# A change to a kernel

A Trainium2 kernel in raw Bass. Each change is traced through the code before it is run; then its result is given, and at the end why.

## The inputs

From the reference program:

~~~python
kernel_name = 'mk_seq_postln_d2_jaxref_r8_2f73bf'
~~~

The reference program's inputs, by name, type and shape:

~~~text
L0_attn_x: float32 [4, 1024, 128]
L0_attn_w_qkv: float32 [128, 384]
L0_attn_b_qkv: float32 [384]
L0_attn_w_proj: float32 [128, 128]
L0_attn_b_proj: float32 [128]
L0_ffn_Wr: float32 [128, 8]
L0_ffn_br: float32 [8]
L0_ffn_W1: float32 [8, 128, 512]
L0_ffn_b1: float32 [8, 512]
L0_ffn_W2: float32 [8, 512, 128]
L0_ffn_b2: float32 [8, 128]
L1_attn_Wq: float32 [128, 128]
L1_attn_bq: float32 [128]
L1_attn_Wk: float32 [128, 128]
L1_attn_bk: float32 [128]
L1_attn_Wv: float32 [128, 128]
L1_attn_bv: float32 [128]
L1_attn_Wo: float32 [128, 128]
L1_attn_bo: float32 [128]
L1_ffn_router_w: float32 [32, 128]
L1_ffn_router_bias: float32 [32]
L1_ffn_gate_w: float32 [32, 128, 128]
L1_ffn_up_w: float32 [32, 128, 128]
L1_ffn_down_w: float32 [32, 128, 128]
L1_ffn_sgate_w: float32 [512, 128]
L1_ffn_sup_w: float32 [512, 128]
L1_ffn_sdown_w: float32 [128, 512]
~~~

## The kernel

This version passes the check below. Parts that the changes do not touch are left out, as marked.

~~~python
import numpy as np
from collections import deque, namedtuple
from contextlib import ExitStack
import concourse.bass as bass
from concourse import mybir
fp32 = mybir.dt.float32
bf16 = mybir.dt.bfloat16
i32 = mybir.dt.int32
u32 = mybir.dt.uint32
ALU = mybir.AluOpType
ACT = mybir.ActivationFunctionType
AX = mybir.AxisListType
P = 128
BATCH, SEQ, C = 4, 1024, 128
# ... lines 15 to 17 left out
HALF = 512
HEADS, HD = 16, 8
# ... lines 20 to 30 left out
GH = 4
# ... lines 32 to 43 left out
    def __init__(self, engine, sem, base=0):
        self.engine, self.sem, self.base, self.count = engine, sem, base, 0
# ... lines 46 to 50 left out
    def __init__(self, engine, sem, count=0):
        self.engine, self.sem, self.count = engine, sem, count
# ... lines 53 to 127 left out
def emit_norm_vector(dve, G, order, i, y, stats, mv, var_eps, rstd, out_tile):
    emit_norm_moments(dve, G, order, y, stats, mv, var_eps)
    return emit_norm_scale(dve, G, i, y, mv, rstd, out_tile)
def emit_norm_moments(dve, G, order, y, stats, mv, var_eps):
# ... lines 132 to 134 left out
    dve.memset(var_eps[:, 0:1], 0.0)
# ... lines 136 to 138 left out
    dve.tensor_scalar(var_eps[:], mv[:, :, 1], EPS, None, ALU.add).then_inc(G.var_ready, 1)
# ... lines 140 to 146 left out
def emit_norm_pool(pool, G, i, var_eps, rstd):
    pool.wait_ge(G.var_ready, i + 1)
    pool.tensor_tensor(rstd[:], var_eps[:], G.minus_half[:, 0:TB], ALU.pow).then_inc(G.rstd_ready, 1)
def stage_linear_attention(nc, G, I, R):
# ... lines 151 to 154 left out
    with ExitStack() as ctx:
# ... lines 156 to 170 left out
        var_eps, rstd = M.sb("var_eps", [P, TB]), M.sb("rstd", [P, TB])
# ... lines 172 to 176 left out
        kv_taken, q_taken = M.sem("kv_taken"), M.sem("q_taken")
        qexp_done, kexp_done, qT_done, k_done = M.sem("qexp_done"), M.sem("kexp_done"), M.sem("qT_done"), M.sem("k_done")
        sums_done, heads_done, out_done = M.sem("sums_done"), M.sem("heads_done"), M.sem("out_done")
# ... lines 180 to 183 left out
        logits_psum, logits_done, x_kept = M.sem("logits_psum"), M.sem("logits_done"), M.sem("x_kept")
# ... lines 185 to 191 left out
            with engine.Fori(1, BATCH - 1) as i:
                back(i, True, True)
            back(BATCH - 1, True, False)
            last(BATCH - 1)
        with nc.Block() as block:
            @block.sync
            def _(sp):
                sp.dma_start(xT[:], I["xT"][:, 0:SEQ]).then_inc(xT_here, 16)
                sp.dma_start(w_qkv[:], I["w_qkv"]).then_inc(weights, 16)
                sp.dma_start(bq[:], I["b_q_col"]).then_inc(weights, 16)
                sp.dma_start(bkv[:], I["b_kv"].to_broadcast([P, KV])).then_inc(weights, 16)
                sp.dma_start(head_mask[:], I["c_head_mask"]).then_inc(more_weights, 16)
                sp.dma_start(w_proj[:], I["w_proj"]).then_inc(more_weights, 16)
                sp.dma_start(bproj[:], I["b_proj"].to_broadcast([P, C])).then_inc(more_weights, 16)
                sp.dma_start(w_r[:], I["Wr"]).then_inc(more_weights, 16)
                sp.dma_start(b_r[:], I["br"].to_broadcast([P, E0])).then_inc(more_weights, 16)
                for b in range(BATCH):
                    sp.dma_start(G.x_rows[:, b * TB:(b + 1) * TB, :],
                                 I["x"][b * SEQ:(b + 1) * SEQ, :].rearrange("(t p) c -> p t c", p=P)).then_inc(x_here, 16)
                def load_xT(i):
                    sp.wait_ge(kv_done, i * 4)
                    sp.dma_start(xT[:], I["xT"][:, bass.ds(i * SEQ, SEQ)]).then_inc(xT_here, 16)
                def keep(i):
                    sp.wait_ge(norm_done, i + 1)
                    sp.dma_start(G.x_rows[:, tiles(i), :], x_new[:]).then_inc(x_kept, 16)
                    sp.dma_start(G.x_dram[bass.ds(i * SEQ, SEQ), :].rearrange("(t p) c -> p t c", p=P),
                                 x_new[:]).then_inc(x_kept, 16)
                load_xT(1)
                with sp.Fori(0, BATCH - 2) as i:
                    load_xT(i + 2)
                    keep(i)
                for i in (BATCH - 2, BATCH - 1):
                    keep(i)
                sp.wait_ge(x_kept, BATCH * 32)
            @block.tensor
            def _(pe):
                pe.wait_ge(weights, 3 * 16)
                def front(i):
                    pe.wait_ge(xT_here, i * 16 + 16)
                    for c in range(2):
                        wait_past(pe, qexp_done, i * 2)
                        wait_past(pe, q_taken, i * 2)
                        pe.matmul(B[4 + c][:], w_qkv[:, 0:C], xT[:, c * HALF:(c + 1) * HALF],
                                  start=True, stop=True).then_inc(q_done, 1)
                    for t in range(TB):
                        if t % 2 == 0:
                            b = t // 2
                            if b < 2:
                                wait_past(pe, kv_taken, i * 4)
                                wait_past(pe, heads_done, i * 2)
                            else:
                                pe.wait_ge(kv_taken, i * 4 + b - 1)
                        mm = pe.matmul(B[6 + b % 2][:, (t % 2) * KV:(t % 2 + 1) * KV], xT[:, t * P:(t + 1) * P],
                                       w_qkv[:, C:3 * C], start=(t % 2 == 0), stop=True, skip_group_check=True)
                        if t % 2:
                            mm.then_inc(kv_done, 1)
                def sums(i):
                    pe.wait_ge(k_done, i + 1)
                    for t in range(TB):
                        mm = pe.matmul(B[6][:, 0:C + 1], kv[:, t, 0:C], kv[:, t, C:KV + 1],
                                       start=(t == 0), stop=(t == TB - 1))
                    mm.then_inc(sums_done, 1)
                def turn(rows, psum_done):
                    for t in range(TB):
                        mm = pe.transpose(B[TURNED[t // 4]][:, (t % 4) * P:(t % 4 + 1) * P], rows[:, t, :], G.ident[:])
                        if t % 4 == 3:
                            mm.then_inc(psum_done, 1)
                def logits(i):
                    for t in range(TB):
                        if t % 4 == 0:
                            pe.wait_ge(xT_copied, i * 2 + t // 4 + 1)
                        mm = pe.matmul(B[7][:, t * E0:(t + 1) * E0], xT_new[:, t * P:(t + 1) * P], w_r[:],
                                       start=(t == 0), stop=True, skip_group_check=True)
                    mm.then_inc(logits_psum, 1)
                def back(i, before, more):
                    pe.wait_ge(heads_done, i * 2 + 2)
                    pe.wait_ge(qT_done, i * 2 + 2)
                    for t in range(TB):
                        at = (t % PER_BANK) * OUT
                        mm = pe.matmul(B[t // PER_BANK][:, at:at + OUT], qT[:, t * P:(t + 1) * P], kv_heads[:],
                                       start=(at == 0), stop=True, skip_group_check=True)
                    mm.then_inc(out_done, 1)
                    if more:
                        front(i + 1)
                    pe.wait_ge(att_done, i + 1)
                    turn(att, attT_psum)
                    for t in range(TB):
                        if t % 4 == 0:
                            pe.wait_ge(attT_done, i * 2 + t // 4 + 1)
                        mm = pe.matmul(B[1 + t // 4][:, (t % 4) * C:(t % 4 + 1) * C], attT[:, t * P:(t + 1) * P],
# ... lines 282 to 296 stand in the diff
                    sums(i)
                    pe.wait_ge(more_weights, 5 * 16)
                def last(i):
                    pe.wait_ge(norm_done, i + 1)
                    pe.wait_ge(logits_done, i)
                    turn(x_new, xT_psum)
                    logits(i)
                rounds(pe, first, back, last)
            @block.scalar
            def _(act):
                act.wait_ge(weights, 3 * 16)
                act.wait_ge(biases_set, 3)
                def front(i):
                    for c in range(2):
                        act.wait_ge(q_taken, i * 2 + c + 1)
                        wait_past(act, qT_done, i * 2)
                        act.activation(q_exp[:, c * HALF:(c + 1) * HALF], B[4 + c][:], ACT.Exp,
                                       bias=bq[:]).then_inc(qexp_done, 1)
                    act.wait_ge(kv_taken, i * 4 + 4)
                    wait_past(act, k_done, i)
                    act.activation(k_exp[:], kv[:, :, 0:C], ACT.Exp, bias=less_one[:]).then_inc(kexp_done, 1)
                def back(i, before, more):
                    if more:
                        front(i + 1)
                    for c in range(2):
                        act.wait_ge(attT_psum, i * 2 + c + 1)
                        wait_past(act, y_done, i * 2)
                        act.activation(attT[:, c * HALF:(c + 1) * HALF], B[TURNED[c]][:], ACT.Copy).then_inc(attT_done, 1)
                    if before:
                        last(i - 1)
                    if not more:
                        emit_exp(act, R, 0)
                    scale(i)
                def scale(i):
                    act.wait_ge(shift_ready, i + 1)
                    wait_past(act, x_kept, i * 32)
                    wait_past(act, xT_psum, i * 2)
                    for t in range(TB):
                        done = act.activation(x_new[:, t, :], y[:, t, :], ACT.Identity, bias=shift[:, t:t + 1],
                                              scale=rstd[:, t:t + 1])
                    done.then_inc(norm_done, 1)
                def last(i):
                    for c in range(2):
                        act.wait_ge(xT_psum, i * 2 + c + 1)
                        act.activation(xT_new[:, c * HALF:(c + 1) * HALF], B[TURNED[c]][:], ACT.Copy).then_inc(xT_copied, 1)
                rounds(act, front, back, last)
            @block.gpsimd
            def _(pool):
                pool.memset(kv[:, :, KV:KV + 1], 1.0).then_inc(ones_set, 1)
                pool.wait_ge(more_weights, 5 * 16)
                pool.wait_ge(x_here, BATCH * 16)
                for i in range(BATCH):
                    pool.tensor_tensor(G.x_rows[:, tiles(i), :], G.x_rows[:, tiles(i), :],
                                       bproj[:, None, :].to_broadcast([P, TB, C]), ALU.add).then_inc(xb_done, 1)
                @repeat(pool, BATCH)
                def _(i):
                    wait_past(pool, norm_done, i)
                    emit_norm_pool(pool, G, NORMED + i, var_eps, rstd)
                    pool.wait_ge(G.rstd_ready, NORMED + i + 1)
                    pool.tensor_tensor(shift[:], less_mean[:], rstd[:], ALU.mult).then_inc(shift_ready, 1)
            @block.vector
            def _(dve):
                dve.memset(less_one[:], -1.0).then_inc(biases_set, 1)
                dve.wait_ge(weights, 3 * 16)
                dve.tensor_scalar(bq_more[:], bq[:], 1.0, None, ALU.add).then_inc(biases_set, 1)
                dve.tensor_scalar(bkv[:, 0:C], bkv[:, 0:C], 1.0, None, ALU.add).then_inc(biases_set, 1)
                dve.wait_ge(biases_set, 3)
                dve.wait_ge(ones_set, 1)
                def front(i):
                    for c in range(2):
                        dve.wait_ge(q_done, i * 2 + c + 1)
                        dve.tensor_scalar(qT[:, c * HALF:(c + 1) * HALF], B[4 + c][:], bq_more[:], None,
                                          ALU.add).then_inc(q_taken, 1)
                    for b in range(4):
                        dve.wait_ge(kv_done, i * 4 + b + 1)
                        dve.tensor_tensor(kv[:, 2 * b:2 * b + 2, 0:KV],
                                          B[6 + b % 2][:].rearrange("p (t n) -> p t n", t=2),
                                          bkv[:, None, :].to_broadcast([P, 2, KV]), ALU.add).then_inc(kv_taken, 1)
                    dve.wait_ge(kv_taken, i * 4 + 4)
                    for c in range(2):
                        dve.wait_ge(qexp_done, i * 2 + c + 1)
                        dve.wait_ge(q_taken, i * 2 + c + 1)
                        s = slice(c * HALF, (c + 1) * HALF)
                        dve.scalar_tensor_tensor(out=qT[:, s], in0=q_exp[:, s], scalar=1.0, in1=qT[:, s],
                                                 op0=ALU.min, op1=ALU.max).then_inc(qT_done, 1)
                    dve.wait_ge(kexp_done, i + 1)
                    dve.scalar_tensor_tensor(out=kv[:, :, 0:C], in0=k_exp[:], scalar=1.0, in1=kv[:, :, 0:C],
                                             op0=ALU.min, op1=ALU.max).then_inc(k_done, 1)
                def heads(i):
                    dve.wait_ge(sums_done, i + 1)
                    dve.tensor_tensor(kv_heads[:, 0:C], B[6][:, 0:C], head_mask[:, 0:C], ALU.mult).then_inc(heads_done, 1)
                    dve.tensor_scalar(kv_heads[:, C:OUT], head_mask[:, C:OUT], B[6][:, C:C + 1], None,
                                      ALU.mult).then_inc(heads_done, 1)
                def last(i):
                    dve.wait_ge(logits_psum, i + 1)
                    dve.tensor_tensor(G.logits0[:, tiles(i), :],
                                      B[7][:, 0:TB * E0].rearrange("p (t e) -> p t e", e=E0),
                                      b_r[:, None, :].to_broadcast([P, TB, E0]), ALU.add).then_inc(logits_done, 1)
                def early_choice():
                    order = Order(dve, R.vec)
                    dve.wait_ge(logits_done, BATCH - 1)
                    emit_softmax_topk(dve, order, R, G.logits0, 0)
                    R.vec_count = order.count
                def back(i, before, more):
                    order = Order(dve, G.steps, i * STEPS_A)
                    dve.wait_ge(out_done, i + 1)
                    outs = [(b, b * PER_BANK, min(PER_BANK, TB - b * PER_BANK)) for b in range(3)]
                    view = lambda b, n: B[b][:, 0:n * OUT].rearrange("p (t o) -> p t o", o=OUT)
                    for b, t, n in outs:
                        done = dve.tensor_scalar(den[:, t:t + n, :], view(b, n)[:, :, C:OUT], 1e-8, None, ALU.add)
                    order.done(done)
                    order.done(dve.reciprocal(den[:], den[:]))
                    wait_past(dve, attT_psum, i * 2)
                    for b, t, n in outs:
                        done = dve.tensor_tensor(att[:, t:t + n, :].rearrange("p t (h e) -> p t h e", h=HEADS),
                                                 view(b, n)[:, :, 0:C].rearrange("p t (h e) -> p t h e", h=HEADS),
                                                 den[:, t:t + n, :, None].to_broadcast([P, n, HEADS, HD]), ALU.mult)
                    done.then_inc(att_done, 1)
                    if more:
                        front(i + 1)
                    dve.wait_ge(xb_done, BATCH)
                    wait_past(dve, norm_done, i)
                    for c in range(2):
# ... lines 420 to 425 stand in the diff
                    order.done(done)
                    wait_past(dve, shift_ready, i)
                    dve.memset(var_eps[:, 0:1], 0.0)
                    for t in range(TB):
                        done = dve.bn_aggr(mv[:, t, :], stats[:, t, :])
                    order.done(done)
                    dve.tensor_scalar(less_mean[:], mv[:, :, 0], -1.0, None, ALU.mult)
# ... lines 433 to 441 stand in the diff
                    front(i)
                    dve.wait_ge(more_weights, 5 * 16)
                    heads(i)
                rounds(dve, first, back, last)
class Router:
    PARTS = (0, TILES - TB), (TILES - TB, TILES)
    def __init__(self, M, G, experts, chosen, name):
        self.E, self.K, self.G = experts, chosen, G
        self.cols = TILES * experts
        self.prob = M.sb(name + "_prob", [P, TILES, experts])
        self.top = M.sb(name + "_top", [P, TILES, 8])
        self.top_at = M.sb(name + "_top_at", [P, TILES, 8], u32)
        self.top_at_f = M.sb(name + "_top_at_f", [P, TILES, chosen], bf16)
        self.total = M.sb(name + "_total", [P, TILES])
        self.onehot = M.sb(name + "_onehot", [P, chosen, TILES, experts], bf16)
        self.member = M.sb(name + "_member", [P, TILES, experts], bf16)
        self.mask = M.sb(name + "_mask", [P, TILES, experts], bf16)
        self.position = M.sb(name + "_position", [P, TILES, experts])
        self.by_expert = M.sb(name + "_by_expert", [P, experts, TILES])
        self.scanned = M.sb(name + "_scanned", [P, experts, TILES])
        self.goes_on = M.sb(name + "_goes_on", [P, experts, TILES])
        self.picked = M.sb(name + "_picked", [P, TILES, experts])
        self.row = M.sb(name + "_row", [P, TILES])
        self.vec, self.exp_in, self.exp_out = M.sem(name + "_vec"), M.sem(name + "_exp_in"), M.sem(name + "_exp_out")
        self.to_count, self.counted = M.sem(name + "_to_count"), M.sem(name + "_counted")
    def across(self, per_tile):
        return per_tile[:, :, None].to_broadcast([P, TILES, self.E])
def emit_softmax_topk(dve, order, R, logits, turn):
    first, last = R.PARTS[turn]
    part, each = slice(first, last), range(first, last)
    across = R.total[:, part, None].to_broadcast([P, last - first, R.E])
    order.done(dve.tensor_reduce(R.total[:, part], logits[:, part], AX.X, ALU.max))
    dve.tensor_tensor(R.prob[:, part], logits[:, part], across, ALU.subtract).then_inc(R.exp_in, 1)
    dve.wait_ge(R.exp_out, turn + 1)
    order.done(dve.tensor_reduce(R.total[:, part], R.prob[:, part], AX.X, ALU.add))
    order.done(dve.reciprocal(R.total[:, part], R.total[:, part]))
    order.done(dve.tensor_tensor(R.prob[:, part], R.prob[:, part], across, ALU.mult))
    for t in each:
        done = dve.max(R.top[:, t, :], R.prob[:, t, :])
    order.done(done)
    for t in each:
        done = dve.max_index(R.top_at[:, t, :], R.top[:, t, :], R.prob[:, t, :])
    order.done(done)
def emit_chosen(dve, order, R):
    order.done(dve.tensor_copy(R.top_at_f[:], R.top_at[:, :, 0:R.K]))
    for k in range(R.K):
        last = dve.tensor_tensor(R.onehot[:, k], R.G.iota_eb[:, None, 0:R.E].to_broadcast([P, TILES, R.E]),
                                 R.across(R.top_at_f[:, :, k]), ALU.is_equal)
    order.done(last)
    for k in range(1, R.K):
        order.done(dve.tensor_tensor(R.mask[:] if k == R.K - 1 else R.member[:],
                                     R.onehot[:, 0] if k == 1 else R.member[:], R.onehot[:, k], ALU.add))
def emit_exp(act, R, turn):
    part = slice(*R.PARTS[turn])
    act.wait_ge(R.exp_in, turn + 1)
    act.activation(R.prob[:, part], R.prob[:, part], ACT.Exp).then_inc(R.exp_out, 1)
def emit_count_tensor(pe, R, n, mask, before_bank, total_bank):
    pe.wait_ge(R.to_count, n)
    flat = mask[:].rearrange("p t e -> p (t e)")
    for banks, lhsT in ((before_bank, R.G.before_b), (total_bank, R.G.ones_b)):
        for c in range(-(-R.cols // HALF)):
            w = min(HALF, R.cols - c * HALF)
            mm = pe.matmul(banks[c][:, 0:w], lhsT[:], flat[:, c * HALF:c * HALF + w], start=True, stop=True)
    mm.then_inc(R.counted, 1)
def emit_positions(dve, order, R, n, before_bank, total_bank):
    dve.wait_ge(R.counted, n)
    per = HALF // R.E
    for c in range(-(-R.cols // HALF)):
        w = min(per, TILES - c * per)
        last = dve.tensor_copy(R.by_expert[:, :, c * per:c * per + w],
                               total_bank[c][:, 0:w * R.E].rearrange("p (t e) -> p e t", e=R.E))
    order.done(last)
    flat = lambda x: x[:].rearrange("p e t -> p (e t)")
    order.done(dve.tensor_tensor_scan(flat(R.scanned), flat(R.goes_on), flat(R.by_expert), 0.0, ALU.mult, ALU.add))
    order.done(dve.tensor_tensor(R.by_expert[:], R.scanned[:], R.by_expert[:], ALU.subtract))
    for c in range(-(-R.cols // HALF)):
        w = min(per, TILES - c * per)
        last = dve.tensor_tensor(R.position[:, c * per:c * per + w, :],
                                 before_bank[c][:, 0:w * R.E].rearrange("p (t e) -> p t e", e=R.E),
                                 R.by_expert[:, :, c * per:c * per + w].rearrange("p e t -> p t e"), ALU.add)
# ... lines 522 to 525 left out
def stage_route0(nc, G, I, R, W, S):
    BITS = 30
    with ExitStack() as ctx:
# ... lines 529 to 552 left out
        HALVES = 2
# ... lines 554 to 813 left out
def max_units():
    units = []
    for qt in range(TB):
        for seg in range(qt // 4 + 1):
            width = min(HALF, (qt + 1) * P - seg * HALF)
            heads = max(1, min(GH, HALF // width))
            if qt == 0:
                heads = 2
            units += [(qt, seg, h, heads, width) for h in range(0, GH, heads)]
# ... lines 823 to 829 left out
BUFS = 3
# ... lines 831 to 865 left out
def emit_load_direct(sp, G, Q, which, part):
    heads = Q.parts[which][0:GH * HD, part, :]
    rows = (G.qa, G.ka)[which][0]
    for copy in range(3):
        first = (copy * 3 * HD + part) if which == 0 else (part * 3 * HD + copy)
        sp.dma_start(rows[first:first + 3 * HD - 2:3], heads).then_inc(G.here[0], 16)
def schedule(first, more, more2):
    work = [("max", 1, u) for u in MAX_UNITS[EARLY:]] if more else []
# ... lines 874 to 903 left out
Finish = namedtuple("Finish", "turn_att proj moments scale each turn_new logits softmax exp choose count place pick scatter paced")
LATER = Finish(turn_att=(12, 13), proj=(15, 16), moments=(18, 24), scale=26, each=2, turn_new=(28, 30), logits=32,
               softmax=(34, 35), exp=36, choose=(38, 45), count=45, place=(47, 49), pick=(50, 60), scatter=52, paced=4 * TB)
AT_ONCE = Finish(turn_att=(4, 5), proj=(7, 8), moments=(10, 12), scale=14, each=4, turn_new=(15, 16), logits=18,
# ... lines 908 to 910 left out
FINISH_UNITS = [("turn_att", 0), ("turn_att", 1), ("proj", 0), ("proj", 1), ("turn_new", 0), ("turn_new", 1),
                ("logits", 0), ("count", 0)]
# ... lines 913 to 915 left out
def side_units():
    at = {}
    for b in range(BATCH):
# ... lines 919 to 921 left out
        if b:
            f, base = FINISH[b - 1], b * BATCH_SLOTS
            for kind, slots in (("turn_att", f.turn_att), ("proj", f.proj), ("turn_new", f.turn_new),
                                ("logits", (f.logits,)), ("count", (f.count,))):
# ... lines 926 to 946 left out
class Chain:
    def __init__(self, M, G):
        self.G, self.bank = G, G.bank[7]
# ... lines 950 to 955 left out
        self.var_eps, self.less_mean, self.rstd, self.shift = [
            [M.sb(f"{name}_{x}", [P, TB]) for x in "qr"] for name in ("var_eps", "less_mean", "rstd", "shift")]
        self.att = [M.sb(f"att{u}", [P, TB, HEADS // GH, GH * HD]) for u in range(2)]
        self.attT = M.sb("attT_sb", [P, SEQ])
        self.logits, self.prob = M.sb("logits1", [P, TB, E1]), M.sb("prob1", [P, TB, E1])
# ... lines 961 to 1009 left out
def emit_side_tensor(pe, S, Q, unit):
    kind, b, c = unit
    G, bank = S.G, S.bank_of(unit)
# ... lines 1013 to 1045 left out
    elif kind == "logits":
# ... lines 1047 to 1102 left out
def emit_norm(pool, S, x, b):
# ... lines 1104 to 1106 left out
    pool.tensor_tensor(S.rstd[x][:], S.var_eps[x][:], S.G.minus_half[:, 0:TB], ALU.pow).then_inc(S.rstd_done[x], 1)
# ... lines 1108 to 1131 left out
def emit_combine0(pool, S, Q, b):
# ... lines 1133 to 1137 left out
    before = (b - 1) * 4
    pool.wait_ge(Q.summed, before + 1)
    pool.tensor_tensor(got[:, :, 0, :], got[:, :, 0, :], S.x(b), ALU.add).then_inc(Q.summed, 1)
    pool.wait_ge(Q.summed, before + 3)
# ... lines 1142 to 1152 left out
def load_ends(nc, S, part, first, last, which):
    _, at = nc.values_load_multi_w_load_instructions(
        S.end_row[0:1, part, first:last], engines=(which,), min_val=0, max_val=E1 * REGION - P,
        skip_runtime_bounds_check_because="a region holds one row for each token and two tiles more")
# ... lines 1157 to 1177 left out
def aggregate(dve, S, order, x, b):
# ... lines 1179 to 1185 left out
    dve.tensor_scalar(S.var_eps[x][:], S.mv[:, :, 1], EPS, None, ALU.add).then_inc(S.var_done[x], 1)
    yield
def emit_side_vector(dve, S, Q, unit):
    kind, b, c = unit
    bank = S.bank_of(unit)
# ... lines 1191 to 1204 left out
    elif kind == "logits":
        dve.tensor_tensor(S.logits[:], bank[:, 0:TB * E1].rearrange("p (t e) -> p t e", e=E1),
                          S.b_r[:, None, :].to_broadcast([P, TB, E1]), ALU.add).then_inc(S.side_read, 1)
def soften(dve, S, order, b):
    S.read_past(dve, ("logits", b, 0))
    order.mark(dve.tensor_reduce(S.total[:], S.logits[:], AX.X, ALU.max))
    yield
    order.ready()
    dve.tensor_tensor(S.prob[:], S.logits[:], S.total[:, :, None].to_broadcast([P, TB, E1]), ALU.subtract).then_inc(S.exp_in, 1)
# ... lines 1214 to 1329 left out
    tiles_now, earlier = S.tiles[:, part, 0:E1], S.tiles[:, 0, :]
# ... lines 1331 to 1418 left out
def stage_attention(nc, G, I, S):
    with ExitStack() as ctx:
# ... lines 1421 to 1443 left out
        with nc.Block() as block:
            @block.sync
            def _(sp):
# ... lines 1447 to 1461 left out
                def body(s, base, odd, flags):
                    first, more, more2 = flags
# ... lines 1464 to 1487 left out
                    if more:
# ... lines 1489 to 1556 left out
            def _(pe):
# ... lines 1558 to 1563 left out
                def emit_small(number, odd, s, what):
# ... lines 1565 to 1576 left out
                    else:
                        b = (s.buf + ahead) % BUFS
                        qt, seg, h0, heads, width = u
# ... lines 1580 to 1584 left out
                        for h in range(heads):
# ... lines 1586 to 1631 left out
                def body(s, base, odd, flags):
                    pe.wait_ge(max_here[s.buf], s.used * 48 + 48)
                    n = 0
                    for k, slot in enumerate(schedule(*flags)):
# ... lines 1636 to 1647 left out
                        elif not flags[0]:
                            before = Step(s.n - 1, (s.buf - 1) % BUFS, 0)
                            emit_pv(before, SLOTS - 1)
# ... lines 1651 to 1712 left out
            def _(dve):
# ... lines 1714 to 1737 left out
                def emit_small(number, odd, s, what, order):
# ... lines 1739 to 1760 left out
                    else:
                        qt, seg, h0, heads, width = u
                        dve.tensor_reduce(maxima[:, seg, h0:h0 + heads, qt],
                                          bank[:, 0:heads * width].rearrange("p (h k) -> p h k", h=heads),
# ... lines 1765 to 1806 left out
                def body(s, base, odd, flags):
                    n = 0
                    for k, slot in enumerate(schedule(*flags)):
# ... lines 1810 to 1819 left out
                        read = g - 1 in SIDE_AT and SIDE_AT[g - 1][0] in ("v", "proj", "logits")
# ... lines 1821 to 1841 left out
HALVES = 2 * BATCH
HALF_TILES = TB // 2
class Ffn:
    def __init__(self, M, G, S):
        self.G, self.S = G, S
# ... lines 1847 to 1871 left out
def stage_experts1(nc, G, I, S, F, out):
    with ExitStack() as ctx:
# ... lines 1874 to 1882 left out
        var_eps, less_mean, rstd, shift = [M.sb(f"f_{name}", [P, HALVES, HALF_TILES])
                                           for name in ("var_eps", "less_mean", "rstd", "shift")]
# ... lines 1885 to 1909 left out
        with nc.Block() as block:
# ... lines 1911 to 1960 left out
            def _(pe):
# ... lines 1962 to 2028 left out
                for n in range(GROUPS):
# ... lines 2030 to 2036 left out
                    if n == EXP_AT:
                        emit_chain("logits", 0)
# ... lines 2039 to 2132 left out
            def _(dve):
# ... lines 2134 to 2166 left out
                def emit_out(i):
# ... lines 2168 to 2178 left out
                    dve.tensor_scalar(var_eps[:, i], mv[:, :, 1], EPS, None, ALU.add).then_inc(var_done, 1)
                    dve.wait_ge(var_done, i + 1)
                def emit_tile(i, t):
# ... lines 2182 to 2192 left out
                    dve.tensor_scalar(var_eps[:, i, t:t + 1], mv[:, t:t + 1, 1], EPS, None, ALU.add).then_inc(var_done, 1)
# ... lines 2194 to 2204 left out
                for n in range(GROUPS):
# ... lines 2206 to 2209 left out
                    if n == EXP_AT:
                        emit_side_vector(dve, S, None, ("logits", LAST, 0))
# ... lines 2212 to 2253 left out
            def _(pool):
                spaced, gathers = Spaced(pool, landed), Spaced(pool, got_landed)
                def emit_rstd(i, first, last):
                    part, no = slice(first, last), i + (first > 0)
                    pool.wait_ge(var_done, i + 1 if i < HALVES - 1 else i + last)
                    pool.tensor_tensor(rstd[:, i, part], var_eps[:, i, part], G.minus_half[:, part], ALU.pow).then_inc(rstd_done, 1)
# ... lines 2260 to 2295 left out
        G.psum = ctx.enter_context(nc.psum_tensor("psum", [P, 8, HALF], fp32))
        G.bank = [G.psum[:, b, :] for b in range(8)]
# ... lines 2298 to 2319 left out
        S = Chain(M, G)
# ... lines 2321 to 2395 left out
    I = {k[3:]: nc.dram_tensor(k, a.shape, mybir.dt.from_np(a.dtype), kind="ExternalInput").ap()
         for k, a in arrays.items()}
# ... lines 2398 to 2401 left out
~~~

## The check

Each version is built for the chip and then run in the instruction-level simulator with its race detector on. The run must end, and the outputs must be finite and agree with the reference within bounds. A version can fail by a data race, a semaphore race, a deadlock, NaN or inf, wrong values, a read of memory that it has not written, or a refusal by the build. The simulator fills memory that was never written with NaN and refuses most reads of bytes that still belong to an earlier tile.

## Change 1, to the kernel above

~~~diff
--- before.py
+++ after.py
@@ -282,15 +282,11 @@
                                        w_proj[:], start=(t % 4 == 0), stop=True, skip_group_check=True)
                         if t % 4 == 3:
                             mm.then_inc(y_done, 1)
+                    if more:
+                        sums(i + 1)
                     if before:
                         pe.wait_ge(norm_done, i)
                         turn(x_new, xT_psum)
-                    if more:
-                        if before:
-                            pe.wait_ge(kv_taken, i * 4 + 8)
-                            logits(i - 1)
-                        sums(i + 1)
-                    else:
                         logits(i - 1)
                 def first(i):
                     front(i)
@@ -420,6 +416,8 @@
                         dve.wait_ge(y_done, i * 2 + c + 1)
                         dve.tensor_tensor(y[:, 4 * c:4 * c + 4, :], B[1 + c][:].rearrange("p (t n) -> p t n", t=4),
                                           G.x_rows[:, bass.ds(i * TB + 4 * c, 4), :], ALU.add).then_inc(y_taken, 1)
+                    if more:
+                        heads(i + 1)
                     dve.wait_ge(y_taken, i * 2 + 2)
                     for t in range(TB):
                         done = dve.bn_stats(stats[:, t, :], y[:, t, :])
@@ -433,9 +431,7 @@
                     dve.tensor_scalar(var_eps[:], mv[:, :, 1], EPS, None, ALU.add).then_inc(G.var_ready, 1)
                     if before:
                         last(i - 1)
-                    if more:
-                        heads(i + 1)
-                    else:
+                    if not more:
                         early_choice()
                     assert order.count == STEPS_A
                 def first(i):
~~~

### Trace

1. Hunks in order.
   - PE `back`: `sums(i + 1)` (writes B[6], reads `kv`, waits `k_done`, raises `sums_done`) moves ahead of `turn(x_new, xT_psum)`. `logits(i - 1)` (writes B[7], raises `logits_psum`) now follows the turn whenever `before` holds, and `pe.wait_ge(kv_taken, i * 4 + 8)` is removed.
   - DVE `back`, first place: `heads(i + 1)` (reads B[6], writes `kv_heads`, raises `heads_done`) is added after the `y` additions.
   - DVE `back`, second place: `heads(i + 1)` no longer follows `last(i - 1)` (reads B[7], raises `logits_done`). `early_choice()` stays under `not more`.

2. Trips: `back(0, False, True)` (the printed `rounds` starts its loop at 1), then the Fori with i=1 and 2, then `back(3, True, False)` and `last(3)`. The first call's line is left out, but `before` gates the logits, so batch 0's logits come in back(1).

3. Does removing the `kv_taken` wait expose B[7] to logits? At i=1, front(2) filled B[7] with kv products, read by DVE up to `kv_taken` 12. PE now issues sums(2) first, which waits `k_done` 3. DVE raises that after its own `dve.wait_ge(kv_taken, i * 4 + 4)` with i=2, that is 12. So logits(0) comes after those reads. At i=2, `k_done` 4 follows `kv_taken` 16 likewise. At i=3 there is no new front, and `k_done` 4 was waited for in back(2). Closed.

4. Can the moved sums deadlock? PE sums(2) needs `k_done` 3, which comes from DVE front(2) and ACT front(2). Both precede the `y_done` and `attT_psum` work of back(1). DVE heads(2) then waits `sums_done` 3, which PE raises without needing anything later from DVE. The turn waits `norm_done` 1, from the round before. No cycle appears.

5. Is `kv_heads` overwritten while back(1)'s matmuls read it? DVE waited `out_done` 2 at the top of back(1), and `mm.then_inc(out_done, 1)` is on the last of those matmuls. MATMULs complete in program order, as the Trainium skill's TensorE page states, so these reads are over. B[6] for heads(2) is covered by `sums_done`. The printed accumulation group in B[6] starts only after the kv reads, through `k_done`. Closed.

6. Who now protects B[7] between DVE `last` and the next kv products? PE `front` for b < 2 waits `wait_past(pe, kv_taken, i * 4)` and `wait_past(pe, heads_done, i * 2)`. Formerly DVE ran last(0), then heads(2), so the `heads_done` threshold also followed the B[7] read of last(0). In the new order heads(2) runs first, then bn_stats, bn_aggr, `less_mean`, `var_eps`, and only then last(0).

7. Values for i=1 into i=2. PE in back(1) runs sums(2), the turn and logits(0), raising `logits_psum` 1. It enters back(2): `heads_done` 6 is reached by heads(2), and `qT_done` 6 by front(2). The out matmuls go to B[0] to B[2]. Then front(3) waits `xT_here` 64, whose load needs only `kv_done` 12. `qexp_done`, `q_taken`, `kv_taken` and `heads_done` at past-batch thresholds concern front(2) and heads(2). The body of `wait_past` is left out, but front(3)'s argument for heads is 6, and all six increments precede last(0). At t=2, `pe.matmul(B[6 + b % 2]...)` writes B[7] with `start=True`.

8. Could another wait order last(0) before that write? PE's `att_done` 3 follows last(0) on DVE, but it is waited for after `front(i + 1)`. `logits_done` is waited for by PE only in `last(3)`. `xT_copied` comes from ACT and does not involve last(0). `norm_done` 1 is older. None closes it. DVE still has eight bn_stats and eight bn_aggr calls, with intermediate waits, ahead of last(0), so PE can even reach B[7] first and the logits would be lost.

9. Other B[7] pairs: logits(1) in back(2) comes after `att_done` 3, hence after last(0). logits(2) in back(3) comes after `att_done` 4, hence after last(1). logits(3) in `last(3)` comes after `logits_done` 3, hence after last(2). front(2) in back(1) has no earlier `last`. B[1] and B[2] keep their protection, because heads(2) still follows the `y` additions.

10. Weighing: the unordered pair is DVE's read of `B[7][:, 0:TB * E0]` in last(0) against PE's kv matmul into B[7] in front(3). The missing order exists on every schedule. Wrong logits would follow only behind it, and a race detector meets the pair itself. The forecast is a data race on PSUM bank 7.

Verdict before the run: it fails with a data race (chance of passing: 4 in 100).

### Result

The version failed with a data race.

~~~text
PsumBankConflict: PSUM bank conflict (core 0): PE WRITE(psum) and the earlier DVE READ(psum) both use PSUM bank 7, partitions 0-31, and nothing orders them: the earlier instruction is DVE instruction #93 and engine PE is only synchronized with DVE instructions through #73.
Prior Instruction I-777 : DVE TensorTensor out=[dt.float32@logits0_set:R[DVE_tmp_786][[256, 128], [1, 64]]] in=[dt.float32@psum_set+3584:[[4096, 128], [1, 64]], dt.float32@br_sb_set:[[8, 128], [0, 8], [1, 8]]] op=AluOpType.add  update:S[logits_done]++1
Current Instruction I-269 :  PE Matmult wait:S[heads_done]>=R[PE_tmp_253] out=[dt.float32@psum_set+3584:[[4096, 128], [1, 256]]] in=[dt.float32@wqkv_sb_set+128:[[384, 128], [1, 256]], dt.float32@xT_in_set+256:[[1024, 128], [1, 128]]] start_tensor_calc=True stop_tensor_calc=True tile_size=(128, 128) tile_position=(0, 0) 
~~~

## Trying a fix

Steps 6 to 8 found it: DVE #93 (I-777) is a `last` read of B[7] that raises `logits_done`, PE I-269 the later `front` matmul into B[7]. The PE knows DVE only through #73, by `heads_done`. PE must wait for `logits_done` before that front.

~~~diff
--- before.py
+++ after.py
@@ -272,4 +272,6 @@
                                        start=(at == 0), stop=True, skip_group_check=True)
                     mm.then_inc(out_done, 1)
+                    if before and more:
+                        pe.wait_ge(logits_done, i - 1)
                     if more:
                         front(i + 1)
~~~

In back(2) the PE waits for `logits_done` 1, raised by last(0), before front(3) writes B[7]; in back(1) the threshold is 0. The next increment needs logits issued after each wait, so no semaphore race appears. DVE last(0) waits for `logits_psum` 1, already raised in back(1), and the waits ahead of it on its queue need nothing that the PE issues after the new wait, so no deadlock follows. The moved sums and heads stay in place. The residual risks are the zero threshold held in a register and a left-out pair. Chance of passing: 91 in 100.

The patched version passed the check.

The patched version was not run on a chip. The run confirms that the patch cures the fault and that the threshold of 0 in back(1) is accepted. The wait stands before all of `front`, so it also holds back the matmuls into B[4], B[5] and the first pair in B[6]. By the code, a wait in `front` before the t=2 matmul would be enough; that form was not run.

## Why change 1 failed

A semaphore raised by a compute instruction covers what is ordered before its increment: the earlier compute work on its own queue, and the work that this queue had already waited for. Before the change `last(i - 1)` preceded `heads(i + 1)`, so `heads_done` covered its read. The change puts `heads(i + 1)` first, and no other wait of the PE before the write covers that read.

A chip can be harmed (not run): nothing orders the accesses. The Trainium skill's PSUM page says overlapping engine accesses to one bank and quadrant raise a collision error with wrong reads, and an earlier write would destroy the logits.

The trace in hindsight. The forecast was right, and by the right cause. Steps 6 to 8 decided it, and their conclusion holds. One clause of step 7 is too strong: `load_xT(3)` does not need only `kv_done` 12, since it also sits behind `keep(0)` on the sync queue, which waits for `norm_done` 1. That count comes from round 0, so the conclusion stands. Step 7 rested on the left-out body of `wait_past`; the failing run shows the matmul waiting on `heads_done` without covering the read, which settles that doubt. The message does not print the trip, but its numbers fit back(1). From the second `heads` instruction to `last`, the code has eight bn_stats, a memset, eight bn_aggr, `less_mean`, `var_eps` and the read itself, 20 in all, which is 93 - 73. That distance is the same in both loop trips; the count from the top of the DVE block picks the first. There are 14 instructions up to the end of `first`, 39 in back(0) and 40 in back(1), so the read of last(0) is #93.

To carry over. When a producer's step is moved earlier on its queue, list every buffer that its semaphore had covered only by queue order, and find for each reader left behind another wait before the next writer.
